# A change to a kernel

A Trainium2 kernel in raw Bass. Each change is traced through the code before it is run; then its result is given, and at the end why.

## The inputs

From the reference program:

~~~python
kernel_name = 'mk_metaformer_d1_conv_nchw128_r2_5d9802'
~~~

The reference program's inputs, by name, type and shape:

~~~text
x: float32 [4, 64, 32, 32]
L0_conv_wq: float32 [64, 64]
L0_conv_wk: float32 [64, 64]
L0_conv_wv: float32 [64, 64]
L0_conv_rel_x: float32 [4, 7]
L0_conv_rel_y: float32 [4, 7]
L0_ffn_ffn_w1: float32 [33, 19, 64, 256]
L0_ffn_ffn_b1: float32 [33, 19, 256]
L0_ffn_ffn_w2: float32 [33, 19, 256, 64]
L0_ffn_ffn_b2: float32 [33, 19, 64]
L0_ffn_wq: float32 [33, 19, 64, 64]
L0_ffn_wk: float32 [33, 19, 64, 64]
L0_ffn_wv: float32 [33, 19, 64, 64]
L0_ffn_wo: float32 [33, 19, 64, 64]
L0_ffn_attn_mask: bool [33, 19]
L0_ffn_ffn_mask: bool [33, 19]
~~~

## The kernel

This version passes the check below. Parts that the changes do not touch are left out, as marked.

~~~python
from contextlib import ExitStack
import concourse.bass as bass
from concourse import mybir
F32 = mybir.dt.float32
F32R = mybir.dt.float32r
I32 = mybir.dt.int32
U32 = mybir.dt.uint32
U8 = mybir.dt.uint8
ALU = mybir.AluOpType
ACT = mybir.ActivationFunctionType
X = mybir.AxisListType.X
P = 128
C = 64
HH, WW = 32, 32
NPOS = HH * WW
COLS = 2 * NPOS
KS, PAD = 7, 3
HP, WP = HH + 2 * PAD, WW + 2 * PAD
BR, BC = 8, 16
KR, KC = BR + KS - 1, BC + KS - 1
NKEY = KR * KC
NCH, CH = 3, 103
NPAIR = 16
XROW, YROW = 64, 96
TX, TY = 32 + KC - 1, 32 + KR - 1
NBLK = NPOS // (BR * BC)
NB, NOPS, HID = 33, 19, 256
NTILE = 16
NT = 2 * NTILE
NKC = NPOS // P
# ... lines 31 to 39 stand in the diff
        def sb(name, shape, dt=F32):
            return ctx.enter_context(nc.sbuf_tensor(name, shape, dt))
        def sem(name):
            return ctx.enter_context(nc.semaphore(name))
        ps = ctx.enter_context(nc.psum_tensor("ps", [P, 8, 512], F32))
        eye = sb("eye", [P, P])
# ... lines 46 to 48 left out
        idle_in = sb("idle_in", [P, 512])
# ... lines 50 to 52 left out
        wqk = sb("wqk", [C, P])
        wqk_bd = sb("wqk_bd", [P, P])
        wq_nat = sb("wq_nat", [C, C])
        wk_nat = sb("wk_nat", [C, C])
        wv_bd = sb("wv_bd", [P, P])
        rel_tab = sb("rel_tab", [C, TX + TY])
# ... lines 59 to 63 left out
        x2 = sb("x2", [P, 2, HH, WW])
# ... lines 65 to 77 left out
        prob = sb("prob", [P, 2, 2, NCH * CH])
# ... lines 79 to 82 left out
        masks8 = sb("masks8", [NOPS, 2, NB], U8)
        kinds = sb("kinds", [NOPS, 2, NB])
        iota = sb("iota", [NOPS, NB])
# ... lines 86 to 91 left out
        twice_w = sb("twice_w", [P, P])
# ... lines 93 to 99 left out
        pr = late[:, COLS:2 * COLS].rearrange("p (n k) -> p n k", n=2)
        h_pad = late[:, 0:n_v].rearrange("p (a h w) -> p a h w", a=2, w=WP)
        h_in = h_pad[:, :, PAD:PAD + HH, PAD:PAD + WW]
        w1d = sb("w1d", [P, HID])
        w2p = sb("w2p", [P, W2COLS])
# ... lines 105 to 111 stand in the diff
            info_read ffn_done table_ready table_spilled table_loaded
            inv_ready aw_loaded fw_loaded fold_ready fold_a fold_d g_ready g_high g_low
            vo_ready vo_copied s_ready s_negmax s_exp s_rinv s_prob s_turned s_pt s_pv
            h_ready twice_set twice_ready twice_high twice_low key_high key_twin key_low key_low_twin
            hid_ready relu_act relu_dve hid_down summed stored""".split()
        S = {n: sem(n) for n in names}
        x_parts = [[x[2 * h + b2] for h in range(2)] for b2 in range(2)]
        o_parts = [[out[2 * h + b2].rearrange("c r w -> c (r w)") for h in range(2)] for b2 in range(2)]
        x2f = x2.rearrange("p a h w -> p (a h w)")
        block = ctx.enter_context(nc.Block())
# ... lines 122 to 130 stand in the diff
                return eng.snap(n_att, min_val=0, max_val=NB) + eng.snap(n_ffn, min_val=0, max_val=NB)
            def load_next():
                eng.wait_ge(S["table_loaded"], 16)
                eng.wait_ge(S["decided"], sections() + 1)
                eng.sem_inc(S["passed"], 1)
                eng.load(op, idx8[0:1, 0:1])
                at = (eng.snap(op, min_val=0, max_val=NOPS - 1) * (NB + 1)
                      + eng.snap(cur, min_val=0, max_val=NB))
                eng.load(entry, table[0:1, bass.ds(at, 1)])
                eng.sem_inc(S["info_read"], 1)
                eng.reg_alu(step, entry, 2, op=ALU.arith_shift_right)
                eng.reg_alu(am, entry, 1, op=ALU.bitwise_and)
# ... lines 143 to 162 stand in the diff
                    eng.reg_alu(stride, step, last, op=ALU.subtract)
                    eng.reg_mov(last, step)
            return load_next, run, sections
        @block.sync
# ... lines 167 to 174 stand in the diff
            sp.wait_ge(S["w_zeroed"], 1)
            for h in range(2):
                sp.dma_start(wv_bd[C * h:C * h + C, C * h:C * h + C], w_v).then_inc(S["w_loaded"], 16)
            for h in range(2):
                for y in range(2):
                    sp.dma_start(masks_in[C * h + 32 * y:C * h + 32 * y + 32, :],
                                 masks[C * y:C * y + 32, :]).then_inc(S["c_loaded"], 16)
            for h in range(2):
                sp.dma_start(onehot[C * h:C * h + C], key_onehot[:, 0:KR, :]).then_inc(S["k_loaded"], 16)
            sp.wait_ge(S["table_ready"], 1)
            sp.dma_start(next_steps, ahead_i[:]).then_inc(S["table_spilled"], 16)
            sp.wait_ge(S["table_spilled"], 16)
            sp.dma_start(table[:], next_steps.rearrange("p n -> (p n)").unsqueeze(0)
                         ).then_inc(S["table_loaded"], 16)
            def attention(a, f, ev, row):
                sp.wait_ge(S["fold_d"], a + 1)
                sp.dma_start(wa[:], attn_pack[bass.ds(row, 1)].rearrange("o c k d -> (o c) k d")
                             ).then_inc(S["aw_loaded"], 16)
            def feed_forward(a, f, ev, row):
                sp.wait_ge(S["ffn_done"], f + 1)
# ... lines 195 to 200 left out
            load_next, run, sections = routing(sp)
            load_next()
            run(attention, feed_forward)
            base = sp.snap(4 * sp.snap(sections()))
            for j in range(4):
                sp.wait_ge(S["summed"], base + j + 1)
                sp.sem_inc(S["passed"], 1)
                for h in range(2):
                    sp.dma_start(o_parts[j // 2][h][:, (j % 2) * 512:(j % 2) * 512 + 512],
                                 osum[C * h:C * h + C, j * 512:j * 512 + 512]).then_inc(S["stored"], 16)
            sp.wait_ge(S["stored"], 16 * 8)
        @block.gpsimd
        def _(pool):
            nc.gpsimd.memset(ones_c[:], 1.0)
# ... lines 215 to 221 stand in the diff
            nc.gpsimd.memset(qk_bd[:], 0.0)
            nc.gpsimd.memset(vo_bd[:], 0.0).then_inc(S["zeroed"], 1)
            for p in range(NPAIR):
                b2, hb, xb = p // 8, p % 8 // 2, p % 2
                pool.wait_ge(S["v_copied"], 2 * b2 + (1 if hb == 0 else 2))
# ... lines 227 to 241 left out
        def _(pe):
            def centre(j):
                nc.tensor.matmul(ps[:, j, :], centre_w[:], x2f[:, j * 512:j * 512 + 512],
                                 start=True, stop=True).then_inc(S["centred"], 1)
            def variance(k, j):
                pe.wait_ge(S["squared"], 4 * k + j + 1)
                if j >= 2:
                    pe.wait_ge(S["h_ready" if k else "normed"], j - 1)
                for s in range(4):
                    mm = nc.tensor.matmul(ps[32 * s:32 * s + 32, 4 + 2 * (j % 2), 0:P], mean_w[:, P:P + 32],
                                          sq[:, j * 512 + P * s:j * 512 + P * s + P], start=True, stop=True)
                mm.then_inc(S["var_ready"], 1)
            def spread(k, j):
                pe.wait_ge(S["inv_ready"], 4 * k + j + 1)
                for odd in range(2):
                    for r in range(2):
                        mm = nc.tensor.matmul(ps[:, 4 + 2 * (j % 2) + r, P * odd:P * odd + P],
# ... lines 259 to 264 stand in the diff
            pe.wait_ge(S["t_loaded"], 48)
            pe.wait_ge(S["eye_loaded"], 16)
            nc.tensor.transpose(ps[0:C, 5, 0:C], wqk[:, C:P], eye[0:C, 0:C]).then_inc(S["wk_turned"], 1)
            for h in range(2):
                nc.tensor.matmul(ps[C * h:C * h + C, 7, 0:TX + TY], wq_nat[:], rel_tab[:],
                                 start=True, stop=True)
            pe.wait_ge(S["wk_copied"], 1)
            for h in range(2):
                mm = nc.tensor.matmul(ps[C * h:C * h + C, 7, P:P + C], wq_nat[:], wk_nat[:],
                                      start=True, stop=True)
            mm.then_inc(S["tab_ready"], 1)
            def queries(j):
                pe.wait_ge(S["normed"], j + 1)
                r0 = 16 * (j % 2)
                nc.tensor.matmul(ps[:, QBANK[j], :], wqk_bd[:], h_in[:, j // 2, r0:r0 + 16, :],
                                 start=True, stop=True).then_inc(S["q_ready"], 1)
            def values(j):
                pe.wait_ge(S["normed"], 3)
                r0 = 16 * (j % 2)
                nc.tensor.matmul(ps[:, VBANK[j], :], wv_bd[:], h_in[:, j // 2, r0:r0 + 16, :],
                                 start=True, stop=True).then_inc(S["v_ready"], 1)
            def biases(a, half):
                pe.wait_ge(S["normed"], 2 + 2 * a)
                bank = BBANK[2 * a + half]
# ... lines 289 to 292 left out
                for i in range(8):
                    c = 8 * half + i
                    for h in range(2):
# ... lines 296 to 298 left out
                        mm = nc.tensor.matmul(by_row[C * h + 32:C * h + C, :, :, i, :],
# ... lines 300 to 302 left out
                mm.then_inc(S["bias_ready"], 1)
            pe.wait_ge(S["centre_ready"], 1)
            pe.wait_ge(S["x0_loaded"], 32)
            centre(0)
            centre(1)
            variance(0, 0)
            pe.wait_ge(S["x1_loaded"], 32)
            centre(2)
# ... lines 311 to 331 stand in the diff
                if p >= 2:
                    pe.wait_ge(S["exp_done"], p - 1)
                for h in range(2):
                    nc.tensor.matmul(ps[:, 2 * xb + h, 0:NKEY], q_blk[C * h:C * h + C, a, blk, :],
                                     h_pad[C * h:C * h + C, a, BR * hb:BR * hb + KR, BC * xb:BC * xb + KC],
                                     start=True, stop=False)
                for h in range(2):
                    mm = nc.tensor.matmul(ps[:, 2 * xb + h, 0:NKEY], b_blk[C * h:C * h + C, a, blk, :],
                                          onehot[C * h:C * h + C, :, 0:KC], start=False, stop=True)
                mm.then_inc(S["scores_ready"], 1)
            def turn_values(p):
                pp = p % 2
                pe.wait_ge(S["v_staged"], p + 1)
                if p > 0:
                    pe.wait_ge(S["vk_copied"], p)
                for c in range(NCH):
                    mm = nc.tensor.transpose(ps[0:CH, 6, c * P:c * P + P],
                                             v_st[:, pp, c * CH:c * CH + CH], eye[:])
                mm.then_inc(S["v_turned"], 1)
            def turn_probs(p):
                pp = p % 2
                pe.wait_ge(S["probs_ready"], p + 1)
                if p > 0:
                    pe.wait_ge(S["pt_copied"], p)
                for h in range(2):
                    for c in range(NCH):
                        mm = nc.tensor.transpose(ps[0:CH, 4 + h, c * P:c * P + P],
                                                 prob[:, pp, h, c * CH:c * CH + CH], eye[:])
                mm.then_inc(S["probs_turned"], 1)
            def mix(p):
                pp = p % 2
                pe.wait_ge(S["pt_copied"], p + 1)
                pe.wait_ge(S["vk_copied"], p + 1)
                if p > 0:
                    pe.wait_ge(S["mixed"], p)
                for c in range(NCH):
                    for h in range(2):
                        mm = nc.tensor.matmul(ps[C * h:C * h + C, 7, 0:P],
                                              v_key[0:CH, pp, c, C * h:C * h + C],
# ... lines 371 to 412 stand in the diff
            def turn_row(bank, src=h2):
                nc.tensor.transpose(ps[0:1, bank, 0:P], src[:, 0:1], eye[:]).then_inc(S["row_turned"], 1)
            turn_probs(14)
            turn_row(1, x2f)
            turn_values(15)
            centre(0)
            mix(14)
            turn_probs(15)
            pe.wait_ge(S["decided"], 1)
            centre(1)
            centre(2)
            mix(15)
            variance(1, 0)
# ... lines 426 to 433 stand in the diff
            variance(1, 3)
            spread(1, 2)
            spread(1, 3)
            def attention(a, f, ev, row):
                base = pe.snap(NT * a)
                chunks = pe.snap(4 * pe.snap(a + f))
# ... lines 440 to 442 left out
                for h in range(2):
                    nc.tensor.matmul(ps[C * h:C * h + C, 2, 0:C], wa[:, 0, :], wa[:, 1, :],
                                     start=True, stop=True)
                    mm = nc.tensor.matmul(ps[C * h:C * h + C, 3, 0:C], wa[:, 2, :], wa[:, 3, :],
                                          start=True, stop=True)
                mm.then_inc(S["fold_ready"], 1)
                def twice(c, bank):
                    for h in range(2):
                        mm = nc.tensor.matmul(ps[:, bank + h, :], twice_w[C * h:C * h + C, :],
                                              h2[C * h:C * h + C, c * 512:c * 512 + 512],
                                              start=True, stop=True)
                    mm.then_inc(S["twice_ready"], 1)
                def queries(b2, c):
                    if b2 == 1:
                        pe.wait_ge(S["g_low"], 8 * a + 4 + 2 * c)
                    s0 = b2 * NPOS + c * 512
                    nc.tensor.matmul(ps[:, GBANK[2 * b2 + c], :], qk_bd[:], h2[:, s0:s0 + 512],
                                     start=True, stop=True).then_inc(S["g_ready"], 1)
                def values(b2, cs, bank):
                    for i, c in enumerate(cs):
                        s0 = b2 * NPOS + c * P
                        mm = nc.tensor.matmul(ps[:, bank + i // 4, (i % 4) * P:(i % 4) * P + P],
                                              h2[:, s0:s0 + P], vo_bd[:], start=True, stop=True)
                    mm.then_inc(S["vo_ready"], 1)
                def tile_scores(n):
# ... lines 468 to 477 left out
                    if n >= 2:
                        pe.wait_ge(S["s_exp"], base + n - 1)
                    for c in range(2):
                        for part in range(2):
                            mm = nc.tensor.matmul(ps[:, 2 * h + c, :], g_st[:, b2, h, q0:q0 + P],
                                                  h_st[:, b2, h, part, c * 512:c * 512 + 512],
                                                  start=(part == 0), stop=(part == 1))
# ... lines 485 to 497 stand in the diff
                    pe.wait_ge(S["s_pt"], base + 2 * j + 2)
                    if j == 8:
# ... lines 500 to 502 left out
                    for c in range(NKC):
                        for h in range(2):
                            mm = nc.tensor.matmul(ps[C * h:C * h + C, 7, cols],
                                                  vk[:, g // 2, c, C * h:C * h + C],
                                                  prt[:, g % 2, h, c, cols],
                                                  start=(c == 0), stop=(c == NKC - 1))
                    if j % 4 == 3:
                        mm.then_inc(S["s_pv"], 1)
                pe.wait_ge(S["h_ready"], chunks + 4)
                twice(0, 4)
# ... lines 513 to 518 stand in the diff
                values(0, range(NKC), 4)
                for n in range(NT):
                    if n + 2 < NT:
                        tile_scores(n + 2)
                    if n == NT - 1:
                        mix(14)
# ... lines 525 to 527 left out
                    if n == 1:
                        queries(0, 1)
                    if n == 4:
                        queries(1, 0)
                    if n == 6:
                        queries(1, 1)
                    if n == 8:
                        pe.wait_ge(S["g_low"], 8 * a + 8)
                        values(1, range(4), 6)
# ... lines 537 to 543 stand in the diff
                mix(15)
            def feed_forward(a, f, ev, row):
                chunks = pe.snap(4 * pe.snap(a + f))
                pe.wait_ge(S["fw_loaded"], 48 * (f + 1))
                def up(t, c):
                    set0 = 4 * (t % 2)
                    pe.wait_ge(S["h_ready"], chunks + t + 1)
                    for h in range(2):
                        mm = nc.tensor.matmul(ps[:, set0 + 2 * h + c, :],
# ... lines 553 to 555 left out
                    mm.then_inc(S["hid_ready"], 1)
                def down(t):
                    set0, first = 4 * (t % 2), t // 2
                    for i in range(2):
# ... lines 560 to 562 left out
                        for h in range(2):
                            mm = nc.tensor.matmul(ps[C * h:C * h + C, set0 + first, :],
                                                  w2p[:, c * C:c * C + C], hid[t % 2][:, 2 * h + c, :],
                                                  start=(i == 0), stop=(i == 1))
                    mm.then_inc(S["hid_down"], 1)
# ... lines 568 to 580 left out
                pe.wait_ge(S["decided"], a + f + 2)
# ... lines 582 to 586 left out
        def _(act):
            def load_table(func):
                nc.scalar.activation(spare[:, 0:1], eps_c[:, 0:1], func)
            def square(k, j):
                act.wait_ge(S["centred"], 4 * k + j + 1)
                nc.scalar.activation(sq[:, j * 512:j * 512 + 512], ps[:, j, :],
                                     ACT.Square).then_inc(S["squared"], 1)
                nc.scalar.copy(xc[:, j * 512:j * 512 + 512], ps[:, j, :]).then_inc(S["centre_copied"], 1)
            def root(k, j):
# ... lines 596 to 609 stand in the diff
            act.wait_ge(S["w_zeroed"], 1)
            act.wait_ge(S["wk_turned"], 1)
            nc.scalar.copy(wk_nat[:], ps[0:C, 5, 0:C]).then_inc(S["wk_copied"], 1)
            act.wait_ge(S["tab_ready"], 1)
            for h in range(2):
                nc.scalar.copy(tabs[C * h:C * h + C, h, :], ps[C * h:C * h + C, 7, 0:TX + TY]
                               ).then_inc(S["tab_copied"], 1)
                nc.scalar.copy(wqk_bd[C * h:C * h + C, C * h:C * h + C], ps[C * h:C * h + C, 7, P:P + C]
                               ).then_inc(S["tab_copied"], 1)
# ... lines 619 to 624 left out
            for h in range(2):
                for y in range(2):
                    rows = slice(C * h + 32 * y, C * h + 32 * y + 32)
                    src = masks_in[rows, 0:BR].unsqueeze(2) if y else masks_in[rows, 0:BC].unsqueeze(1)
                    nc.scalar.copy(masks_xy[rows, :].rearrange("p (r c) -> p r c", c=BC),
                                   src.broadcast_to([32, BR, BC])).then_inc(S["masks_set"], 1)
# ... lines 631 to 634 left out
            def copy_queries(j):
                act.wait_ge(S["q_ready"], j + 1)
                r0 = 16 * (j % 2)
                nc.scalar.copy(q_map[:, j // 2, :, r0:r0 + 16, :].rearrange("p x r c -> p r x c"),
                               ps[:, QBANK[j], :].rearrange("p (r x c) -> p r x c", x=2, c=BC)
                               ).then_inc(S["q_copied"], 1)
            def copy_projected(j):
                act.wait_ge(S["v_ready"], j + 1)
                r0 = PAD + 16 * (j % 2)
                nc.scalar.copy(v_pad[:, j // 2, r0:r0 + 16, PAD:PAD + WW],
                               ps[:, VBANK[j], :].rearrange("p (r w) -> p r w", w=WW)
                               ).then_inc(S["v_copied"], 1)
            def exps(p):
                pp = p % 2
                act.wait_ge(S["negmax_ready"], p + 1)
                if p >= 2:
                    act.wait_ge(S["probs_turned"], p - 1)
                for h in range(2):
                    ins = nc.scalar.activation(prob[:, pp, h, 0:NKEY], ps[:, 2 * pp + h, 0:NKEY],
                                               ACT.Exp, bias=negmax[:, pp, h:h + 1],
                                               accum_out=rowsum[:, pp, h:h + 1])
                ins.then_inc(S["exp_done"], 1)
            def copy_turned(p):
                pp = p % 2
                act.wait_ge(S["probs_turned"], p + 1)
                if p >= 2:
                    act.wait_ge(S["pv_done"], p - 1)
                for h in range(2):
                    ins = nc.scalar.copy(prob_t[0:CH, pp, h, :, :],
# ... lines 664 to 679 stand in the diff
            copy_turned(14)
            load_table(ACT.Sqrt)
            copy_turned(15)
# ... lines 683 to 691 left out
            load_next, run, sections = routing(act)
            load_next()
            def attention(a, f, ev, row):
                base = act.snap(NT * a)
# ... lines 696 to 704 left out
                def copy_values(i, b2, c0, bank, banks):
                    act.wait_ge(S["vo_ready"], 3 * a + i + 1)
                    nc.scalar.copy(vk[:, b2, c0:c0 + 4 * banks, :],
                                   ps[:, bank:bank + banks, :].rearrange("p b (c d) -> p (b c) d", c=4)
                                   ).then_inc(S["vo_copied"], 1)
                def exps(n):
                    act.wait_ge(S["s_negmax"], base + n + 1)
                    if n >= 2:
                        act.wait_ge(S["s_turned"], base + n - 1)
                    nc.scalar.activation(pr[:, n % 2, :], ps[:, 2 * (n % 2):2 * (n % 2) + 2, :],
                                         ACT.Exp, bias=negmax[:, 0, n % 2:n % 2 + 1],
                                         accum_out=rowsum[:, 0, n % 2:n % 2 + 1]
                                         ).then_inc(S["s_exp"], 1)
# ... lines 718 to 727 left out
                for h in range(2):
                    ins = nc.scalar.mul(qk_bd[C * h:C * h + C, C * h:C * h + C],
                                        ps[C * h:C * h + C, 2, 0:C], SCALE)
                ins.then_inc(S["fold_a"], 1)
# ... lines 732 to 739 left out
                between = {0: lambda: (key_high(0, 0), key_high(0, 1)),
# ... lines 741 to 746 left out
                           10: lambda: (copy_values(2, 1, 4, 6, 1), key_low_twin(0, 0)),
                           11: lambda: key_low_twin(0, 1),
                           12: lambda: key_low_twin(1, 0), 13: lambda: key_low_twin(1, 1)}
                for n in range(NT):
                    if n + 1 < NT:
                        exps(n + 1)
                    act.wait_ge(S["s_turned"], base + n + 1)
# ... lines 754 to 761 stand in the diff
            def feed_forward(a, f, ev, row):
                act.wait_ge(S["fw_loaded"], 48 * (f + 1))
                def relu(t, i):
# ... lines 765 to 770 left out
                def store(t):
                    act.wait_ge(S["hid_down"], 4 * f + t + 1)
                    act.wait_ge(S["summed"], 4)
                    nc.scalar.activation(h2[:, t * 512:t * 512 + 512], ps[:, 4 * (t % 2) + t // 2, :],
                                         ACT.Identity, bias=w2p[:, 2 * C + 2:2 * C + 3]
                                         ).then_inc(S["h_ready"], 1)
# ... lines 777 to 784 left out
        def _(dve):
            nc.vector.memset(idle_in[:], 0.0).then_inc(S["idle_set"], 1)
# ... lines 787 to 792 left out
            nc.vector.tensor_tensor(centre_w[:], eye[:], mean_w[:, 0:P], ALU.subtract).then_inc(S["centre_ready"], 1)
            def make_table():
                steps = [0]
                def step(ins):
# ... lines 797 to 808 left out
                by, at = 1, 0
                while by < NB:
                    step(nc.vector.tensor_tensor(ahead[:, 1 - at, 0:NB], ahead[:, at, 0:NB],
                                                 ahead[:, at, by:by + NB], ALU.min))
                    by, at = 2 * by, 1 - at
                nc.vector.tensor_copy(ahead_i[:], ahead[:, at, 0:NB + 1]).then_inc(S["table_ready"], 1)
            def inverse(k, j):
                rstd = sq[:, j * 512:j * 512 + P]
                dve.wait_ge(S["std_ready"], 4 * k + j + 1)
                nc.vector.reciprocal(rstd, rstd).then_inc(S["inv_ready"], 1)
            def scale(k, j, done="normed"):
                at, bank = j * 512, 4 + 2 * (j % 2)
                dve.wait_ge(S["centre_copied"], 4 * k + j + 1)
                dve.wait_ge(S["spread_ready"], 4 * k + j + 1)
                if k == 0:
                    r0 = 16 * (j % 2)
                    dst = h_in[:, j // 2, r0:r0 + 16, :].rearrange("p (b r) w -> p b r w", b=2)
                else:
                    dst = h2[:, at:at + 512].rearrange("p (b r w) -> p b r w", b=2, w=WW)
                nc.vector.tensor_tensor(dst,
                                        xc[:, at:at + 512].rearrange("p (b r w) -> p b r w", b=2, w=WW),
# ... lines 830 to 845 stand in the diff
                nc.vector.tensor_tensor(
                    b_map[:, a, :, :, cols],
# ... lines 848 to 860 stand in the diff
                nc.vector.tensor_reduce(negmax[:, pp, :], ps[:, 2 * pp:2 * pp + 2, 0:NKEY], X, ALU.max,
                                        negate=True).then_inc(S["negmax_ready"], 1)
            def normalise(p):
# ... lines 864 to 867 left out
                for h in range(2):
                    ins = nc.vector.tensor_scalar(prob[:, pp, h, 0:NKEY], prob[:, pp, h, 0:NKEY],
                                                  rinv[:, pp, h:h + 1], None, ALU.mult)
                ins.then_inc(S["probs_ready"], 1)
            def copy_values(p):
                pp = p % 2
                dve.wait_ge(S["v_turned"], p + 1)
                if p >= 2:
                    dve.wait_ge(S["pv_done"], p - 1)
                nc.vector.tensor_copy(v_key[0:CH, pp, :, :],
                                      ps[0:CH, 6, 0:NCH * P].rearrange("p (c d) -> p c d", c=NCH)
                                      ).then_inc(S["vk_copied"], 1)
            def add_mixed(p):
                b2, hb, xb = p // 8, p % 8 // 2, p % 2
                dve.wait_ge(S["pv_done"], p + 1)
                win = x2[:, b2:b2 + 1, BR * hb:BR * hb + BR, BC * xb:BC * xb + BC]
                nc.vector.tensor_tensor(win, win,
                                        ps[:, 7, 0:P].rearrange("p (a r c) -> p a r c", a=1, c=BC),
                                        ALU.add).then_inc(S["mixed"], 1)
# ... lines 887 to 904 stand in the diff
                    dve.wait_ge(S["info_read"], readers * ev + readers)
                dve.sem_inc(S["passed"], 1)
                nc.vector.max(top8[:], ps[0:1, bank, 0:NOPS]).then_inc(S["op_max"], 1)
                dve.wait_ge(S["op_max"], n + 1)
                dve.sem_inc(S["passed"], 1)
                nc.vector.max_index(idx8[:], top8[:], ps[0:1, bank, 0:NOPS]).then_inc(S["decided"], 1)
# ... lines 911 to 923 left out
            load_next, run, sections = routing(dve)
            load_next()
            def attention(a, f, ev, row):
                base = dve.snap(NT * a)
                chunks = dve.snap(4 * dve.snap(a + f))
                def twice_low(c, h, bank):
                    s = slice(c * 512, c * 512 + 512)
                    dve.wait_ge(S["twice_high"], 4 * a + TWICE.index((c, h)) + 1)
                    nc.vector.tensor_tensor(h_st[:, 0, h, 1, s], ps[:, bank + h, :], h_f[:, 0, h, 0, s],
                                            ALU.subtract).then_inc(S["twice_low"], 1)
# ... lines 934 to 954 left out
                def split_key(c, h):
# ... lines 956 to 960 left out
                    nc.vector.tensor_tensor(h_st[rows, 1, h, 1, s], h2[rows, cols],
                                            h_f[rows, 1, h, 0, s], ALU.subtract).then_inc(S["key_low"], 1)
                def store(g):
                    s = slice(g * 512, g * 512 + 512)
                    dve.wait_ge(S["s_pv"], 4 * a + g + 1)
                    dve.wait_ge(S["summed"], 4)
                    nc.vector.tensor_copy(h2[:, s], ps[:, 7, :]).then_inc(S["h_ready"], 1)
                    dve.wait_ge(S["h_ready"], chunks + 5 + g)
                    nc.vector.tensor_tensor(osum[:, s], h2[:, s], x2f[:, s], ALU.add).then_inc(S["summed"], 1)
                dve.wait_ge(S["fold_ready"], a + 1)
                for h in range(2):
                    ins = nc.vector.tensor_copy(vo_bd[C * h:C * h + C, C * h:C * h + C],
                                                ps[C * h:C * h + C, 3, 0:C])
                ins.then_inc(S["fold_d"], 1)
# ... lines 975 to 982 left out
                between = {2: lambda: split_key(0, 0),
                           4: lambda: (query_low(0, 1, 0), query_low(0, 1, 1)),
                           5: lambda: (query_low(1, 0, 0), query_low(1, 0, 1)),
# ... lines 986 to 992 stand in the diff
                    normalise(n)
                    if n + 1 < NT:
                        maxima(n + 1)
# ... lines 996 to 1004 left out
            def feed_forward(a, f, ev, row):
# ... lines 1006 to 1030 left out
def constants():
# ... lines 1032 to 1048 left out
    for h in range(2):
        rows = slice(C * h, C * h + C)
        mean_mat[rows, rows] = 1.0 / C
        for slot in range(2):
            at = P + 32 * slot + 16 * slot + 8 * h
# ... lines 1054 to 1056 left out
    iotas = np.tile(4.0 * np.arange(NB, dtype=np.float32), (NOPS, 1))
    return key_onehot, masks, ident, mean_mat, spread_mat, iotas
def kernel(x, L0_conv_wq, L0_conv_wk, L0_conv_wv, L0_conv_rel_x, L0_conv_rel_y,
# ... lines 1060 to 1069 left out
    for c in range(C):
        d = c % (2 * half)
        table, rel, period, length, at = ((0, rel_x, KC, TX, 0) if d < half else (1, rel_y, KR, TY, TX))
# ... lines 1073 to 1084 left out
    key_onehot, masks, ident, mean_mat, spread_mat, iotas = constants()
# ... lines 1086 to 1106 left out
~~~

## The check

Each version is built for the chip and then run in the instruction-level simulator with its race detector on. The run must end, and the outputs must be finite and agree with the reference within bounds. A version can fail by a data race, a semaphore race, a deadlock, NaN or inf, wrong values, a read of memory that it has not written, or a refusal by the build. The simulator fills memory that was never written with NaN and refuses most reads of bytes that still belong to an earlier tile.

## Change 1, to the kernel above

~~~diff
--- before.py
+++ after.py
@@ -31,9 +31,10 @@
 SCALE = float(C) ** -0.5
 LN_C_EPS, LN_T_EPS = 1e-6, 1e-5
 GBANK = (2, 6, 6, 6)
-QBANK, VBANK, BBANK = (0, 1, 7, 7), (4, 5, 7, 7), (2, 3, 6, 7)
+QBANK, VBANK, BBANK = (0, 7, 7, 7), (6, 7, 7, 7), (2, 3, 7, 7)
 W2COLS = 2 * C + 2 + 1
 TWICE = ((0, 0), (1, 0), (0, 1), (1, 1))
+RING = 15
 def build(nc, x, w_qk, w_q, w_v, bias_tables, key_onehot, masks, ident, mean_mat, spread_mat, iotas,
           attn_mask, ffn_mask, attn_pack, ffn_w1, ffn_pack, out):
     with ExitStack() as ctx:
@@ -105,7 +106,7 @@
         hid = [arena[:, t * COLS:t * COLS + COLS].rearrange("p (a b) -> p a b", a=4) for t in range(2)]
         next_steps = nc.dram_tensor("next_steps", (NOPS, NB + 1), I32, kind="Internal").ap()
         names = """x0_loaded x1_loaded eye_loaded w_loaded c_loaded m_loaded t_loaded mean_loaded s_loaded zeroed w_zeroed eps_set
-            idle_set centre_ready centred centre_copied squared var_ready std_ready normed wk_turned wk_copied tab_ready tab_copied masks_set k_loaded q_ready q_copied
+            idle_set centre_ready centred centre_copied squared var_ready std_ready normed wk_turned wk_copied tab_ready tab_copied masks_set pads_set k_loaded q_ready q_copied
             v_ready v_copied bias_ready bias_added v_staged scores_ready
             negmax_ready exp_done rinv_ready probs_ready probs_turned pt_copied v_turned
             vk_copied pv_done mixed spread_ready row_turned dve_step op_max decided passed
@@ -122,9 +123,9 @@
         readers = 4
         def routing(eng):
             name = eng.engine.name
-            op, entry, step, cur, last, stride, am, fm, n_att, n_ffn, event = (
+            op, entry, step, cur, last, stride, am, fm, alone, n_att, n_ffn, event = (
                 eng.alloc_register(f"{name}_{k}")
-                for k in "op entry step cur last stride am fm n_att n_ffn event".split())
+                for k in "op entry step cur last stride am fm alone n_att n_ffn event".split())
             for reg in (n_att, n_ffn, event, cur):
                 eng.reg_mov(reg, 0)
             def sections():
@@ -143,20 +144,29 @@
                 eng.reg_alu(fm, entry, 2, op=ALU.bitwise_and)
                 eng.reg_add(cur, step, 1)
                 eng.reg_alu(cur, cur, NB, op=ALU.min)
+            def do_section(work, done):
+                work(eng.snap(n_att, min_val=0, max_val=NB),
+                     eng.snap(n_ffn, min_val=0, max_val=NB),
+                     eng.snap(event, min_val=0, max_val=NB),
+                     eng.snap(eng.snap(step, min_val=0, max_val=NB - 1) * NOPS
+                              + eng.snap(op, min_val=0, max_val=NOPS - 1)))
+                eng.reg_add(done, done, 1)
             def run_event(attention, feed_forward):
                 def section(mask, work, done):
                     with eng.If(eng.snap(mask, min_val=0, max_val=2) > 0):
-                        work(eng.snap(n_att, min_val=0, max_val=NB),
-                             eng.snap(n_ffn, min_val=0, max_val=NB),
-                             eng.snap(event, min_val=0, max_val=NB),
-                             eng.snap(eng.snap(step, min_val=0, max_val=NB - 1) * NOPS
-                                      + eng.snap(op, min_val=0, max_val=NOPS - 1)))
-                        eng.reg_add(done, done, 1)
+                        do_section(work, done)
                 section(am, attention, n_att)
                 section(fm, feed_forward, n_ffn)
                 eng.reg_add(event, event, 1)
                 load_next()
             def run(attention, feed_forward):
+                eng.reg_alu(alone, am, 1, op=ALU.logical_shift_left)
+                eng.reg_alu(alone, fm, alone, op=ALU.bitwise_and)
+                eng.reg_alu(alone, fm, alone, op=ALU.subtract)
+                with eng.If(eng.snap(alone, min_val=0, max_val=2) > 0):
+                    do_section(feed_forward, n_ffn)
+                    eng.reg_add(event, event, 1)
+                    load_next()
                 eng.reg_mov(last, step)
                 with eng.Fori(step, NB, stride):
                     run_event(attention, feed_forward)
@@ -167,8 +177,9 @@
         def _(sp):
             sp.dma_start(mean_w[:], mean_mat).then_inc(S["mean_loaded"], 16)
             sp.dma_start(x2[0:C, 0], x_parts[0][0]).then_inc(S["x0_loaded"], 16)
-            sp.dma_start(x2[0:C, 1], x_parts[1][0]).then_inc(S["x1_loaded"], 16)
             for r in range(2):
+                if r == 1:
+                    sp.dma_start(x2[0:C, 1], x_parts[1][0]).then_inc(S["x1_loaded"], 16)
                 for odd in range(2):
                     sp.dma_start(spread_w[C * r:C * r + C, odd, :],
                                  spread_mat[C * r:C * r + C, 2 * (2 * r + odd), :]).then_inc(S["s_loaded"], 16)
@@ -215,7 +226,10 @@
             nc.gpsimd.memset(wv_bd[:], 0.0)
             nc.gpsimd.memset(tabs[:], 0.0)
             nc.gpsimd.memset(wqk_bd[:], 0.0).then_inc(S["w_zeroed"], 1)
-            nc.gpsimd.memset(h_pad[:], 0.0)
+            pool.dma_start(masks8[:, 0, :], attn_mask).then_inc(S["m_loaded"], 16)
+            pool.dma_start(masks8[:, 1, :], ffn_mask).then_inc(S["m_loaded"], 16)
+            pool.dma_start(iota[:], iotas).then_inc(S["m_loaded"], 16)
+            nc.gpsimd.memset(h_pad[:], 0.0).then_inc(S["pads_set"], 1)
             nc.gpsimd.memset(v_pad[:], 0.0)
             nc.gpsimd.memset(v_st[:], 0.0)
             nc.gpsimd.memset(prob[:], 0.0)
@@ -259,6 +273,10 @@
                                               spread_w[C * r:C * r + C, odd, :],
                                               sq[C * r:C * r + C, j * 512:j * 512 + P], start=True, stop=True)
                 mm.then_inc(S["spread_ready"], 1)
+            def keep_busy(bank, n):
+                for i in range(n):
+                    nc.tensor.matmul(ps[:, bank, 0:256], idle_in[:, 0:P], idle_in[:, 0:256],
+                                     start=True, stop=True)
             pe.wait_ge(S["idle_set"], 1)
             for i in range(3):
                 nc.tensor.matmul(ps[:, 6, :], idle_in[:, 0:P], idle_in[:], start=True, stop=True)
@@ -311,21 +329,19 @@
             variance(0, 1)
             pe.wait_ge(S["s_loaded"], 64)
             spread(0, 0)
-            centre(3)
             pe.wait_ge(S["tab_copied"], 4)
             spread(0, 1)
+            centre(3)
             variance(0, 2)
             pe.wait_ge(S["centre_copied"], 1)
             queries(0)
-            variance(0, 3)
-            pe.wait_ge(S["centre_copied"], 2)
-            queries(1)
-            spread(0, 2)
             pe.wait_ge(S["centre_copied"], 3)
             biases(0, 0)
-            spread(0, 3)
+            variance(0, 3)
+            spread(0, 2)
             pe.wait_ge(S["centre_copied"], 4)
             biases(0, 1)
+            spread(0, 3)
             def scores(p):
                 a, hb, xb = p // 8, p % 8 // 2, p % 2
                 blk = 4 * xb + hb
@@ -371,42 +387,44 @@
                                               prob_t[0:CH, pp, h, c, :],
                                               start=(c == 0), stop=(c == NCH - 1))
                 mm.then_inc(S["pv_done"], 1)
-            pe.wait_ge(S["w_loaded"], 32)
-            values(0)
             pe.wait_ge(S["k_loaded"], 32)
-            pe.wait_ge(S["q_copied"], 2)
+            pe.wait_ge(S["q_copied"], 1)
             pe.wait_ge(S["bias_added"], 2)
             scores(0)
             scores(1)
+            pe.wait_ge(S["w_loaded"], 32)
+            pe.wait_ge(S["normed"], 4)
+            values(0)
+            queries(1)
+            turn_probs(0)
+            pe.wait_ge(S["v_copied"], 1)
+            turn_values(0)
+            pe.wait_ge(S["q_copied"], 2)
+            scores(2)
             values(1)
-            biases(1, 0)
+            turn_values(1)
             pe.wait_ge(S["v_copied"], 2)
-            turn_probs(0)
-            biases(1, 1)
-            pe.wait_ge(S["bias_added"], 3)
-            turn_values(0)
-            scores(2)
-            turn_values(1)
-            pe.wait_ge(S["bias_added"], 4)
             mix(0)
-            turn_probs(1)
-            scores(3)
-            turn_values(2)
-            mix(1)
-            for p in range(2, NPAIR - 2):
+            for p in range(1, NPAIR - 2):
                 turn_probs(p)
-                if p in (2, 3):
+                turn_values(p + 1)
+                if p < 7:
                     pe.wait_ge(S["mixed"], p)
-                    queries(p)
+                if p < 3:
+                    biases(1, p - 1)
+                if p in (3, 6):
+                    queries(2 + p // 6)
                 if p in (4, 5):
-                    pe.wait_ge(S["mixed"], p)
                     values(p - 2)
                 if p == 6:
+                    pe.wait_ge(S["q_copied"], 3)
+                if p == 10:
                     pe.wait_ge(S["q_copied"], 4)
                 scores(p + 2)
-                turn_values(p + 1)
-                if p in (2, 3):
-                    pe.wait_ge(S["q_copied"], p + 1)
+                if p < 3:
+                    pe.wait_ge(S["bias_added"], p + 2)
+                if p in (3, 6):
+                    pe.wait_ge(S["q_copied"], 3 + p // 6)
                 if p in (4, 5):
                     pe.wait_ge(S["v_copied"], p - 1)
                 mix(p)
@@ -426,8 +444,11 @@
             pe.wait_ge(S["mixed"], NPAIR)
             centre(3)
             variance(1, 1)
+            pe.wait_ge(S["centre_copied"], 5)
+            keep_busy(0, 3)
             spread(1, 0)
             spread(1, 1)
+            keep_busy(0, 3)
             variance(1, 2)
             load_next, run, sections = routing(pe)
             load_next()
@@ -485,13 +506,21 @@
                     mm.then_inc(S["s_ready"], 1)
                 def tile_turn(n):
                     pe.wait_ge(S["s_prob"], base + n + 1)
+                    bank, halves = 4, (0, 1)
                     if n == 0:
                         pe.wait_ge(S["vo_copied"], 3 * a + 1)
-                    else:
+                    elif n < RING:
                         pe.wait_ge(S["s_pt"], base + n)
-                    for c in range(NKC):
-                        mm = nc.tensor.transpose(ps[:, 4 + c // 4, (c % 4) * P:(c % 4) * P + P],
-                                                 pr[:, n % 2, c * P:c * P + P], eye[:])
+                    elif n % 2 == 1:
+                        bank, halves = 5, (1, 0)
+                    if n == RING:
+                        pe.wait_ge(S["decided"], a + f + 2)
+                    for i in halves:
+                        if n >= RING and i == halves[1]:
+                            pe.wait_ge(S["s_pt"], base + n)
+                        for c in range(4 * i, 4 * i + 4):
+                            mm = nc.tensor.transpose(ps[:, bank + i, (c % 4) * P:(c % 4) * P + P],
+                                                     pr[:, n % 2, c * P:c * P + P], eye[:])
                     mm.then_inc(S["s_turned"], 1)
                 def mix(j):
                     g, cols = j // 4, slice(j % 4 * P, j % 4 * P + P)
@@ -513,6 +542,7 @@
                 pe.wait_ge(S["fold_a"], a + 1)
                 queries(0, 0)
                 twice(1, 6)
+                keep_busy(0, 4)
                 tile_scores(0)
                 tile_scores(1)
                 pe.wait_ge(S["fold_d"], a + 2)
@@ -537,7 +567,7 @@
                     if n == 10:
                         pe.wait_ge(S["vo_copied"], 3 * a + 2)
                         values(1, range(4, NKC), 6)
-                    if n == 14:
+                    if n == 12:
                         pe.wait_ge(S["vo_copied"], 3 * a + 3)
                         pe.wait_ge(S["h_ready"], chunks + 5)
                         turn_row(6)
@@ -596,14 +626,11 @@
                 act.wait_ge(S["var_ready"], 4 * k + j + 1)
                 nc.scalar.activation(sq[:, j * 512:j * 512 + P], ps[:, 4 + 2 * (j % 2), 0:P], ACT.Sqrt,
                                      bias=eps_c[:, k:k + 1]).then_inc(S["std_ready"], 1)
-            act.dma_start(wq_nat[:], w_q).then_inc(S["t_loaded"], 16)
-            act.dma_start(wqk[:], w_qk).then_inc(S["t_loaded"], 16)
-            act.dma_start(rel_tab[:], bias_tables).then_inc(S["t_loaded"], 16)
             act.dma_start(eye[:], ident).then_inc(S["eye_loaded"], 16)
             act.dma_start(x2[C:P, 0], x_parts[0][1]).then_inc(S["x0_loaded"], 16)
-            act.dma_start(masks8[:, 0, :], attn_mask).then_inc(S["m_loaded"], 16)
-            act.dma_start(masks8[:, 1, :], ffn_mask).then_inc(S["m_loaded"], 16)
-            act.dma_start(iota[:], iotas).then_inc(S["m_loaded"], 16)
+            act.dma_start(wqk[:], w_qk).then_inc(S["t_loaded"], 16)
+            act.dma_start(wq_nat[:], w_q).then_inc(S["t_loaded"], 16)
+            act.dma_start(rel_tab[:], bias_tables).then_inc(S["t_loaded"], 16)
             act.dma_start(x2[C:P, 1], x_parts[1][1]).then_inc(S["x1_loaded"], 16)
             act.wait_ge(S["eps_set"], 1)
             load_table(ACT.Sqrt)
@@ -664,16 +691,18 @@
                                          ps[0:CH, 4 + h, 0:NCH * P].rearrange("p (c q) -> p c q", c=NCH))
                 ins.then_inc(S["pt_copied"], 1)
             copy_queries(0)
-            copy_queries(1)
+            exps(0)
             act.wait_ge(S["zeroed"], 1)
             copy_projected(0)
-            exps(0)
+            exps(1)
+            copy_queries(1)
+            copy_turned(0)
+            exps(2)
             copy_projected(1)
-            exps(1)
-            for p in range(NPAIR - 2):
+            for p in range(1, NPAIR - 2):
                 copy_turned(p)
-                if p in (2, 3):
-                    copy_queries(p)
+                if p in (3, 6):
+                    copy_queries(2 + p // 6)
                 if p in (4, 5):
                     copy_projected(p - 2)
                 exps(p + 2)
@@ -754,8 +783,9 @@
                     if n % 8 == 0 and n >= 16:
                         act.wait_ge(S["s_pv"], 4 * a + n // 8 - 1)
                     q0 = (n // 2 % 4) * P
+                    bank = 5 if n >= RING and n % 2 == 1 else 4
                     nc.scalar.copy(prt[:, n // 8 % 2, n % 2, :, q0:q0 + P],
-                                   ps[:, 4:6, :].rearrange("p b (c q) -> p (b c) q", c=4)
+                                   ps[:, bank:bank + 2, :].rearrange("p b (c q) -> p (b c) q", c=4)
                                    ).then_inc(S["s_pt"], 1)
                     if n in between:
                         between[n]()
@@ -830,16 +860,12 @@
                                         ps[:, bank:bank + 2, 0:256].rearrange("p b (r w) -> p b r w", w=WW),
                                         ALU.mult).then_inc(S[done], 1)
             make_table()
-            dve.wait_ge(S["zeroed"], 1)
+            dve.wait_ge(S["pads_set"], 1)
             inverse(0, 0)
             inverse(0, 1)
             scale(0, 0)
             scale(0, 1)
             inverse(0, 2)
-            inverse(0, 3)
-            scale(0, 2)
-            scale(0, 3)
-            dve.wait_ge(S["masks_set"], 4)
             def add_bias(a, half):
                 dve.wait_ge(S["bias_ready"], 2 * a + half + 1)
                 cols = slice(8 * half, 8 * half + 8)
@@ -848,13 +874,12 @@
                     ps[:, BBANK[2 * a + half], :].rearrange("p (n r c) -> p n r c", r=BR, c=8),
                     masks_xy.rearrange("p (n r c) -> p n r c", n=1, r=BR)[:, :, :, cols]
                     .broadcast_to([P, NBLK, BR, 8]), ALU.add).then_inc(S["bias_added"], 1)
+            dve.wait_ge(S["masks_set"], 4)
             add_bias(0, 0)
+            inverse(0, 3)
+            scale(0, 2)
             add_bias(0, 1)
-            for h in range(2):
-                for at in range(2):
-                    ins = nc.vector.tensor_copy(twice_w[C * h:C * h + C, C * at:C * at + C],
-                                                eye[C * h:C * h + C, C * h:C * h + C])
-            ins.then_inc(S["twice_set"], 1)
+            scale(0, 3)
             def maxima(p):
                 pp = p % 2
                 dve.wait_ge(S["scores_ready"], p + 1)
@@ -887,18 +912,24 @@
             maxima(0)
             maxima(1)
             normalise(0)
-            add_bias(1, 0)
+            copy_values(0)
             normalise(1)
-            add_bias(1, 1)
-            copy_values(0)
             maxima(2)
             copy_values(1)
             add_mixed(0)
             for p in range(1, NPAIR - 2):
                 normalise(p + 1)
+                copy_values(p + 1)
+                if p < 3:
+                    add_bias(1, p - 1)
                 maxima(p + 2)
-                copy_values(p + 1)
                 add_mixed(p)
+                if p == 7:
+                    for h in range(2):
+                        for at in range(2):
+                            ins = nc.vector.tensor_copy(twice_w[C * h:C * h + C, C * at:C * at + C],
+                                                        eye[C * h:C * h + C, C * h:C * h + C])
+                    ins.then_inc(S["twice_set"], 1)
             def decide(n, bank, ev=None):
                 dve.wait_ge(S["row_turned"], n + 1)
                 if ev is not None:
@@ -986,7 +1017,7 @@
                            6: lambda: split_key(0, 1),
                            7: lambda: (query_low(1, 1, 0), query_low(1, 1, 1)),
                            10: lambda: (split_key(1, 0), split_key(1, 1)),
-                           11: lambda: store(0), 15: lambda: decide(a + f + 1, 6, ev),
+                           11: lambda: store(0), 13: lambda: decide(a + f + 1, 6, ev),
                            19: lambda: store(1), 26: lambda: store(2)}
                 normalise(0)
                 for n in range(1, NT, 2):
~~~

### Trace

1. Hunks in order.
 - Constants: QBANK, VBANK and BBANK get new banks; RING = 15.
 - Semaphore `pads_set` is new; register `alone`; `do_section` and a lone feed-forward run before the loop.
 - SP: `x2[0:C, 1]` loads after two spread loads.
 - Pool: the three `m_loaded` DMAs move here; the `h_pad` memset increments `pads_set`.
 - PE: `keep_busy`; prologue and pair loop reordered; `tile_turn` uses banks 4–6; `turn_row(6)` at n = 12.
 - ACT: DMA order; `exps(0)` moves ahead of `act.wait_ge(S["zeroed"], 1)`; the tile copy picks bank 4 or 5.
 - DVE: waits `pads_set` instead of `zeroed`; `twice_w` build moves to p = 7; scales and biases are interleaved; `decide` moves to 13.

2. Routing. With am = 0 and fm = 2, `alone` = 2 - (2 & 0) = 2 and feed-forward runs. With am = 1 and fm = 2 it is 2 - (2 & 2) = 0; with fm = 0 it is 0. After the lone section `event` rises and `load_next()` advances `step`, as `run_event` does. `last` is set afterwards. Counts stay consistent across the four readers, as each computes the same registers.

3. Input DMAs. `m_loaded` still totals 48 from one queue, and `masks8` and `iota` keep their destinations. `x1_loaded` still reaches 32 and `s_loaded` 64. `t_loaded` reaches 48 whatever the order, and its wait is for the full 48. These close by the full counts.

4. PE prologue against DVE.
 - PE: spread(0,0), spread(0,1), centre(3), variance(0,2), queries(0), biases(0,0), variance(0,3), spread(0,2), biases(0,1), spread(0,3).
 - DVE: inverse 0, 1, scale 0, 1, inverse 2, add_bias(0,0), inverse 3, scale 2, add_bias(0,1), scale 3.
 - spread(0,2) needs `inv_ready` 3, given before add_bias(0,0). spread(0,3) needs `inv_ready` 4, which follows add_bias(0,0), fed by the earlier biases(0,0). No cycle is seen here.
 - ACT's order of squares and roots is in omitted lines; the place of square(0,3) against root(0,1) cannot be checked.

5. Prologue banks.
 - queries(0) goes to bank 0 after `centre_copied` 1. biases(0,0) goes to bank 2 after 3, and biases(0,1) to bank 3 after 4.
 - scores(0) writes 0 and 1 after `q_copied` 1; scores(1) writes 2 and 3 after `bias_added` 2.
 - values(0) in bank 6 and queries(1) in bank 7 follow `normed` 4, when scale(0,3) has read both.
 - turn_values(0) in bank 6 follows `v_copied` 1. values(1) in bank 7 follows `q_copied` 2, and mix(0) in bank 7 follows `v_copied` 2.
 - scores(0) reads image rows up to 10, inside scale(0,0). Every bank reuse has a wait.

6. Pair loop.
 - p = 1: turn_probs(1), turn_values(2), `mixed` 1, biases(1,0) in bank 7, scores(3), `bias_added` 3, mix(1). DVE runs normalise(2), copy_values(2), add_bias(1,0), maxima(3), add_mixed(1). It matches.
 - p = 3: queries(2) in bank 7, `q_copied` 3, mix(3). p = 6: queries(3); scores(8) needs `q_copied` 3, already reached. p = 10: scores(12) waits `q_copied` 4.
 - values(2) and (3) run at p = 4 and 5, before turn_values(8) at p = 7, which needs the staging of pair 8. No deadlock here.

7. Attention ring.
 - n = 15: bank 6 first, after `decided` a + f + 2 ends the row reads, then bank 5 after `s_pt` base + 15.
 - n = 16: bank 4 was last read by copy 14, awaited at n = 15; bank 5 waits `s_pt` base + 16.
 - n = 17: bank 6 was last read by copy 15, whose `s_pt` 16 was awaited.
 - ACT reads `bank = 5` for odd n >= 15, hence banks 5 and 6. The (c q) order survives, since half i sits in bank + i.

8. The removed and moved waits. Pool now issues `memset(h_pad[:], 0.0).then_inc(S["pads_set"], 1)`, then v_pad, v_st, `nc.gpsimd.memset(prob[:], 0.0)`, qk_bd, and vo_bd with `zeroed`. So `pads_set` says nothing about the later memset of `prob`; `zeroed` does.
 - DVE formerly waited `zeroed` before scale(0,0), so every score, maximum and exponential descended from it. That wait is now `pads_set`.
 - ACT formerly waited `zeroed` before `exps(0)`. It now runs `copy_queries(0)`, `exps(0)`, then the wait.

9. Question: does anything else order `exps(0)` after the `prob` memset? `exps(0)` writes `prob[:, 0, h, 0:NKEY]`, with NKEY = 14 × 22 = 308 of 309 columns, all inside the memset.
 - Its printed wait is `negmax_ready` 1; `probs_turned` is waited only for p >= 2.
 - `negmax_ready` 1 comes from maxima(0) after `scores_ready` 1.
 - scores(0) waits `k_loaded` 32, `q_copied` 1 and `bias_added` 2. `q_copied` descends from queries(0), hence `normed` 1, hence DVE's `pads_set`. `bias_added` descends from `bias_ready`, `masks_set` and `normed` 2. `k_loaded` is an SP load behind `w_zeroed`.
 - Pool's earlier signals are `w_zeroed` and `pads_set`, both before the `prob` memset. `v_staged`, the Pool signal after it, is awaited by PE only in turn_values(0), after scores(0) and scores(1).
 - So on the printed lines the ACT write and the Pool memset are unordered. They are separate engines that synchronise only through semaphores, as the Trainium skill's architecture overview states.
 - ACT's few omitted lines before `copy_queries` would have to hold a `zeroed` wait to close this. The printed wait after `exps(0)` suggests none comes earlier, and no printed line closes it.

10. Other parties to the same gap. v_pad is written by copy_projected(0), which stands after the `zeroed` wait. v_st is staged by Pool itself, after its `v_copied` wait. prob[:, 1] is written by exps(1), after the wait. `normalise(0)` also rewrites prob[:, 0] following `exp_done` 1, with the same missing order. `twice_w` is now set at p = 7 and is read only inside attention, behind the `h_ready` waits.

11. Weighing. Banks, ring and routing close. The open place is the `prob` memset on Pool against `exps(0)` on ACT: a write-write pair with no semaphore path. A happens-before race detector would be expected to report it whatever the timing. The likely failure is a data race on `prob`; it meets the run well before any output check.

Verdict before the run: it fails with a data race (chance of passing: 13 in 100).

### Result

The version failed with a data race.

~~~text
RaceCondition: Single-core race (core 0)
WRITE(prob) without proper synchronization with prior op WRITE(prob) which is Pool instruction #15, but this WRITE is only synchronized with Pool instructions through #12.
Prior Instruction I-328 :  PL Memset out=[dt.float32@prob_set:[[1236, 128], [1, 1236]]] mode=Const constant=0 
Current Instruction I-2455 : ACT Activation wait:S[negmax_ready]>=1 out=[dt.float32@prob_set:[[1236, 128], [1, 308]], dt.float32@rowsum_set:[[4, 128], [1, 1]]] in=[dt.float32@ps_set:[[4096, 128], [1, 308]], dt.float32@negmax_set:[[4, 128], [1, 1]], 1, 0] func=ActivationFunctionType.Exp 
~~~

## Trying a fix

Steps 8 and 9 found this: I-328 is Pool's `memset(prob[:], 0.0)`, #15; I-2455 is `exps(0)`, behind `negmax_ready` 1 and covered only through Pool #12. ACT's `zeroed` wait must precede `exps(0)`; that leaves `pads_set` early for the scales and also covers step 10's `normalise(0)`.

~~~diff
--- before.py
+++ after.py
@@ -692,6 +692,6 @@
                 ins.then_inc(S["pt_copied"], 1)
             copy_queries(0)
+            act.wait_ge(S["zeroed"], 1)
             exps(0)
-            act.wait_ge(S["zeroed"], 1)
             copy_projected(0)
             exps(1)
~~~

`zeroed` is raised by the `vo_bd` memset, after the `prob` memset, so both `exps(0)` and, through `exp_done`, `normalise(0)` and `turn_probs(0)` now follow the fill. Pool reaches that signal before its first `v_copied` wait, so no cycle arises on the printed lines. The risk is a second fault that this early race hid, in the square and root order, the pair loop or the ring, where some lines are left out. Chance of passing: 83 in 100.

The patched version passed the check.

The pass confirms that ACT's earlier `zeroed` wait orders `exps(0)` after the `prob` memset; the patched version was not run on a chip. It is a cure, though `zeroed` also takes in the `qk_bd` and `vo_bd` clears. So `exps(0)` also waits for those two clears, which it does not need, as it did before change 1. Raising `pads_set` after the `prob` memset would also serve, but then the scales would wait for the `v_pad`, `v_st` and `prob` clears too. That `normalise(0)` follows through `exp_done` rests on left-out lines.

## Why change 1 failed

The deciding rule, from the Trainium skill's overview, is that engines run in parallel and synchronize only through semaphores. Before the change two `zeroed` waits protected these lines: DVE's before `scale(0, 0)` and ACT's own before `exps(0)`. A chip could be harmed too: a late memset could overwrite exponentials with zeros. That is a possibility of timing, not run.

The trace in hindsight. Steps 8 and 9 decided it, and the verdict before the run was right.

One step is incomplete. Step 9 says "Pool's earlier signals are `w_zeroed` and `pads_set`", but the Pool queue also raises `m_loaded` through three DMAs. Those are issued before the `h_pad` clear, so they order nothing about `prob`.

Step 9's doubt about omitted ACT lines is settled, since the detector found no ordering that reached the `prob` memset. Step 10's second pair, `normalise(0)` against the same memset, is closed in the patched version through `exp_done`, if `normalise` waits for that semaphore as step 10 says; its waits stand in left-out lines. ACT's order of squares and roots (step 4) rests on left-out lines too.

To carry over. When one semaphore for a run of memsets is split so that an early one releases a consumer sooner, list every buffer cleared after the early signal. For each, find what still orders its first use on another engine, a read or a write, after the clear, including uses that had relied on the old wait only through a chain.
